# A change to a kernel

A Trainium2 kernel in raw Bass. Each change is traced through the code before it is run; then its result is given, and at the end why.

## The inputs

From the reference program:

~~~python
kernel_name = 'mk_macaron_d1_jaxref_r8_b13800'
_drawn_inputs = setup_inputs
def setup_inputs(seed: int=0):
    np.random.seed(seed)
    _w = jnp.asarray
    def _L0_attn_setup():
        import math
        import jax, jax.numpy as jnp
        import numpy as np
        HEADS = 16
        key = jax.random.key(seed)
        k1, k2, k3, k4, k5 = jax.random.split(key, 5)
        B, S, D = (2, 256, 128)
        return {'x': jax.random.normal(k1, (B, S, D), dtype=jnp.float32), 'Wqkv': jax.random.normal(k2, (3 * D, D), dtype=jnp.float32) * (1.0 / math.sqrt(D)), 'bqkv': jax.random.normal(k3, (3 * D,), dtype=jnp.float32) * 0.02, 'Wo': jax.random.normal(k4, (D, D), dtype=jnp.float32) * (1.0 / math.sqrt(D)), 'bo': jax.random.normal(k5, (D,), dtype=jnp.float32) * 0.02}
    _L0_attn_in = _L0_attn_setup()
    def _L0_ffn_setup():
        import jax, jax.numpy as jnp
        import numpy as np
        D_MODEL = 128
        D_MLP = 512
        N_EXPERTS = 8
        TOP_K = 2
        BATCH = 1
        POS = 256
        key = jax.random.key(seed)
        k0, k1, k2, k3, k4 = jax.random.split(key, 5)
        s = 0.02
        x = jax.random.normal(k0, (BATCH, POS, D_MODEL), jnp.float32)
        W_gate = jax.random.normal(k1, (D_MODEL, N_EXPERTS), jnp.float32) * s
        We_gate = jax.random.normal(k2, (N_EXPERTS, D_MODEL, D_MLP), jnp.float32) * s
        We_in = jax.random.normal(k3, (N_EXPERTS, D_MODEL, D_MLP), jnp.float32) * s
        We_out = jax.random.normal(k4, (N_EXPERTS, D_MLP, D_MODEL), jnp.float32) * s
        return {'x': x, 'W_gate': W_gate, 'We_gate': We_gate, 'We_in': We_in, 'We_out': We_out}
    _L0_ffn_in = _L0_ffn_setup()
    _d = {'L0_attn_x': _L0_attn_in['x'], 'L0_attn_Wqkv': _L0_attn_in['Wqkv'], 'L0_attn_bqkv': _L0_attn_in['bqkv'], 'L0_attn_Wo': _L0_attn_in['Wo'], 'L0_attn_bo': _L0_attn_in['bo'], 'L0_ffn_W_gate': _L0_ffn_in['W_gate'], 'L0_ffn_We_gate': _L0_ffn_in['We_gate'], 'L0_ffn_We_in': _L0_ffn_in['We_in'], 'L0_ffn_We_out': _L0_ffn_in['We_out']}
    _x0 = _d['L0_attn_x']
    _d['L0_attn_x'] = jax.random.normal(jax.random.fold_in(jax.random.key(seed), 1), (4, 512, 128), dtype=_x0.dtype)
    del _x0
    return _d
def setup_inputs(seed=0):
    import zlib
    import numpy as np
    out = dict(_drawn_inputs(seed))
    spreads = {}
    factors = {'L0_attn_bqkv': 5.671,
     'L0_attn_bo': 2.837,
     'L0_ffn_W_gate': 8.0,
     'L0_ffn_We_gate': 7.041,
     'L0_ffn_We_in': 7.02,
     'L0_ffn_We_out': 7.017}
    for name, (base, spread) in spreads.items():
        noise = np.random.default_rng([zlib.crc32(name.encode()), seed]).standard_normal(out[name].shape)
        drawn = base * np.exp(spread * noise) if base else spread * noise
        out[name] = jnp.asarray(drawn.astype(out[name].dtype))
    for name, factor in factors.items():
        out[name] = (out[name] * factor).astype(out[name].dtype)
    return out
~~~

## The kernel

This version passes the check below. Parts that the changes do not touch are left out, as marked.

~~~python
import concourse.bass as bass
from concourse import mybir
from contextlib import ExitStack
B, S, D = 4, 512, 128
HEADS, HD = 16, 8
F, E = 512, 8
P = 128
TILES = B * S // P
SLOTS = -(-(2 * TILES + E - 1) // 4) * 4
BLK = S // HEADS
NB = P // BLK
G = D // HD
GC = P // BLK
NC = G // GC
KROWS = 3 * HD
WE = 3072
EPS = 1e-5
def tile_no(it, c):
    return c if it is None else it * 4 + c
def half_no(it, c):
    return c // 2 if it is None else it * 2 + c // 2
def quarter_no(it, c):
    return c // 4 if it is None else it + c // 4
def wait(eng, sem, value):
    if isinstance(value, int) and value <= 0:
        return
    eng.wait_ge(sem, value)
def wait_apart(eng, sem, value, ready):
    value = value if isinstance(value, int) else eng.snap(value)
    eng.wait_ge(ready, 1)
    eng.wait_ge(sem, value)
def macaron_kernel(nc, x_in, w_gate_up, w_down, w_att, w_router, b_qk, b_v, b_o, out,
                   slot_x, slot_y, qk_hop, max_hop, att_hop):
    f32, f32r, bf16 = mybir.dt.float32, mybir.dt.float32r, mybir.dt.bfloat16
    i32, u32 = mybir.dt.int32, mybir.dt.uint32
    ALU = mybir.AluOpType
    ACT = mybir.ActivationFunctionType
    X = mybir.AxisListType.X
    ds = bass.ds
    ctx = ExitStack()
    with ctx:
        def sb(name, shape, dt=f32):
            return ctx.enter_context(nc.sbuf_tensor(name, shape, dt))
        def ps(name, shape):
            return ctx.enter_context(nc.psum_tensor(name, shape, f32))
        def sem(name):
            return ctx.enter_context(nc.semaphore(name))
        x_sb = sb("x_sb", [P, TILES, D])
        w_exp = sb("w_exp", [P, E, WE], f32r)
        big = sb("big", [P, 8192])
        stack = sb("stack", [P, 4096], f32r)
        xn_v = sb("xn_v", [P, TILES * D])
        qz = sb("qz", [P, NB, S], f32r)
        kz = sb("kz", [P, NB, S], f32r)
        xT_split = sb("xT_split", [P, 512], f32r)
# ... lines 56 to 62 left out
        ident = sb("ident", [P, P])
# ... lines 64 to 67 left out
        slot_j = sb("slot_j", [1, SLOTS])
        before = sb("before", [P, E, E])
        halves = sb("halves", [P, 3, TILES])
        carrier = sb("carrier", [P, 1])
        st6 = sb("st6", [P, TILES + 1, 6])
        mv = sb("mv", [P, TILES + 1, 2])
        rs = sb("rs", [P, TILES + 1, 4])
# ... lines 75 to 92 left out
        posf = sb("posf", [P, TILES, 2])
        pos = sb("pos", [P, TILES, 2], u32)
        wts = sb("wts", [P, TILES, 2])
        pos_now = sb("pos_now", [P, 2, 2], u32)
        yg = sb("yg", [P, 2, 2, D])
        xn_t = sb("xn_t", [P, 2, D])
        xa_f = sb("xa_f", [P, P])
# ... lines 100 to 110 left out
        cmp = o_sb[:, 2 * P:3 * P].rearrange("p (e n) -> p e n", e=E)
        yB = oB
        xn_all = xn_v[:, :].rearrange("p (n d) -> p n d", n=TILES)
        v_st = xn_v[:, :].rearrange("p (r b c d) -> p r b c d", r=4, b=NB, c=NC)
        stage = big[:, 0:4 * 1536].rearrange("p (r c) -> p r c", r=4)
        zeros = big[:, 6144:7168]
        xg = big[:, 0:512].rearrange("p (r c) -> p r c", r=4)
        s_act = big[:, 512:1536].rearrange("p (r c) -> p r c", r=2)
        h_act = big[:, 1536:2560].rearrange("p (r c) -> p r c", r=2)
        y_out = big[:, 2560:2816].rearrange("p (r c) -> p r c", r=2)
        prob = big[:, :].rearrange("p (a b c s) -> p a b c s", a=2, b=NB, c=2)
        hT_h = stack[:, 0:1024].rearrange("p (r c) -> p r c", r=2)
        hT_l = stack[:, 1024:2048].rearrange("p (r c) -> p r c", r=2)
# ... lines 124 to 127 left out
        def q_st(r):
            return stack[:, 1024 * r:1024 * r + S]
        def k_st(r):
            return stack[:, 1024 * r + S:1024 * r + 2 * S]
# ... lines 132 to 135 left out
        PVB = ps("PVB", [P, 512])
        MISC = ps("MISC", [P, 512])
        SB = [S0, S1]
        ST = [ST0, ST1]
# ... lines 140 to 142 left out
        xg_p = PVB[:, 0:P]
        y_p = MISC[:, 0:2 * D]
        logit_p = MISC[:, 256:512].rearrange("p (k h e) -> p k h e", k=TILES, h=2)
        x_loaded, small_loaded, w_raw = sem("x_loaded"), sem("small_loaded"), [sem(f"w_raw{i}") for i in range(4)]
        zero_ready, zeroed, hop_init = sem("zero_ready"), sem("zeroed"), sem("hop_init")
        stack_ready, pads_ready = sem("stack_ready"), sem("pads_ready")
        a_qz, a_kz, v_ones = [sem(f"a_qz{b}") for b in range(NB)], sem("a_kz"), sem("v_ones")
        const_ready, pool_step = sem("const_ready"), sem("pool_step")
        w_hi_done, w_lo_done = sem("w_hi_done"), sem("w_lo_done")
        small_hi, small_done = sem("small_hi"), sem("small_done")
        dve_step = sem("dve_step")
        class Phase:
            def __init__(self, f):
# ... lines 156 to 158 left out
                    sem(f"xhi_{f}"), sem(f"xlo_{f}"), sem(f"logit_{f}"), sem(f"lgB_{f}"))
                self.lg, self.gap, self.exp2, self.sel = (
                    sem(f"lg_{f}"), sem(f"gap_{f}"), sem(f"exp2_{f}"), sem(f"sel_{f}"))
                self.rank, self.pos, self.slotw, self.sent = (
                    sem(f"rank_{f}"), sem(f"pos_{f}"), sem(f"slotw_{f}"), sem(f"sent_{f}"))
                self.xgT, self.xgh, self.xgl, self.gate = (
                    sem(f"xgT_{f}"), sem(f"xgh_{f}"), sem(f"xgl_{f}"), sem(f"gate_{f}"))
                self.up, self.silu, self.h, self.hT = (
                    sem(f"up_{f}"), sem(f"silu_{f}"), sem(f"h_{f}"), sem(f"hT_{f}"))
                self.hTh, self.hTl, self.outp, self.yB = (
                    sem(f"hTh_{f}"), sem(f"hTl_{f}"), sem(f"outp_{f}"), sem(f"yB_{f}"))
                self.y, self.half, self.combined, self.pos_now = (
                    sem(f"y_{f}"), sem(f"half_{f}"), sem(f"combined_{f}"), sem(f"pos_now_{f}"))
                self.xg = [sem(f"xg{r}_{f}") for r in range(4)]
                self.stored = [sem(f"stored{r}_{f}") for r in range(2)]
                self.gathered = [sem(f"gathered{r}_{f}") for r in range(2)]
        ffn = [Phase(0), Phase(1)]
        a_stats, a_rstd, a_xn, a_xT, a_xah, a_xal = map(sem, (
            "a_stats", "a_rstd", "a_xn", "a_xT", "a_xah", "a_xal"))
# ... lines 178 to 183 left out
        a_st, a_exp, a_pv, a_o = sem("a_st"), sem("a_exp"), sem("a_pv"), sem("a_o")
# ... lines 185 to 187 left out
        stored_out = sem("stored_out")
        a_pool_step, a_ob, a_bn, a_rec = map(sem, ("a_pool_step", "a_ob", "a_bn", "a_rec"))
        class Steps:
            def __init__(self, eng, s):
                self.eng, self.s, self.n = eng, s, 0
            def link(self, ins):
                self.n += 1
                ins.then_inc(self.s, 1)
                self.eng.wait_ge(self.s, self.n)
        def sync_program(sp):
            sp.dma_start(x_sb[:, :, :], x_in.rearrange("(n p) d -> p n d", p=P)).then_inc(x_loaded, 16)
            sp.dma_start(w_small[:, :], w_att).then_inc(small_loaded, 16)
            sp.dma_start(bqk_sb[:, :], b_qk).then_inc(small_loaded, 16)
            sp.dma_start(bv_sb[:, :], b_v).then_inc(small_loaded, 16)
            sp.dma_start(bo_sb[:, :], b_o).then_inc(small_loaded, 16)
            def expert_weights(e):
                r = e % 4
                wait(sp, w_lo_done, e - 3)
                sp.dma_start(stage[:, r, 0:1024].rearrange("p (k f) -> p k f", k=2),
                             w_gate_up[e:e + 1].rearrange("e k p f -> p (e k) f")).then_inc(w_raw[r], 16)
                sp.dma_start(stage[:, r, 1024:1536].rearrange("p (c d) -> p c d", c=4),
                             w_down[e:e + 1].rearrange("e (c p) d -> p (e c) d", p=P)).then_inc(w_raw[r], 16)
            for e in range(4):
                expert_weights(e)
            sp.wait_ge(stack_ready, 1)
            for r in range(2):
                sp.dma_start(qk_hop[r].rearrange("k p s -> p k s"),
                             stack[:, 0:2 * S].rearrange("p (k s) -> p k s", k=2).bitcast(f32)).then_inc(hop_init, 16)
            sp.wait_ge(zero_ready, 1)
            for a in range(0, SLOTS, 8):
                sp.dma_start(slot_x[a * P:(a + 8) * P, :].rearrange("(n p) d -> p n d", p=P),
                             zeros.rearrange("p (n d) -> p n d", d=D)).then_inc(zeroed, 16)
            for e in range(4, E):
                expert_weights(e)
            sp.wait_ge(hop_init, 32)
            slots_sp(sp, 0)
            attention_sp(sp)
            slots_sp(sp, 1)
            q = ffn[1]
            with sp.Fori(0, TILES // 4) as it:
                sp.wait_ge(q.combined, it * 4 + 4)
                sp.dma_start(out.rearrange("(n p) d -> p n d", p=P)[:, ds(it * 4, 4), :],
                             x_sb[:, ds(it * 4, 4), :]).then_inc(stored_out, 16)
            sp.wait_ge(stored_out, 16 * (TILES // 4))
        def slots_sp(sp, f):
            q = ffn[f]
            def load(it, c):
                j, r = tile_no(it, c), c % 4
                wait(sp, q.xgT, j - 3 if not isinstance(j, int) or j >= 4 else 0)
                sp.dma_start(xg[:, r, :], slot_x[ds(j * P, P), :]).then_inc(q.xg[r], 16)
            def store(it, c):
                j, r = tile_no(it, c), c % 2
                sp.wait_ge(q.y, j + 1)
                sp.dma_start(slot_y[ds(j * P, P), :], y_out[:, r, :]).then_inc(q.stored[r], 16)
            sp.wait_ge(q.sent, 16 * 2 * TILES)
            if f == 0:
                sp.wait_ge(w_lo_done, E)
            else:
                sp.wait_ge(a_pv, 2 * TILES)
            ahead = 7
            for c in range(ahead):
                load(None, c)
            with sp.Fori(0, SLOTS // 4 - 2) as it:
                for c in range(4):
                    load(it, c + ahead)
                    store(it, c)
            for c in range(SLOTS - 8, SLOTS):
                if c + ahead < SLOTS:
                    load(None, c + ahead)
                store(None, c)
        def attention_sp(sp):
            def qk_write(it, c):
                n = tile_no(it, c)
                sp.wait_ge(a_qkl, n + 1)
                rows = qk_hop[c % 2].rearrange("k (b r) (g t) -> k (r g) b t", b=NB, g=G)
                for k, part, h in ((0, 0, 0), (0, 1, 1), (0, 2, 0), (1, 0, 0), (1, 1, 0), (1, 2, 1)):
                    sp.dma_start(rows[k, P * part:P * (part + 1)],
                                 qk_hl[:, k, h, :].rearrange("p (b t) -> p b t", t=BLK).bitcast(f32)).then_inc(a_hop, 16)
            def qk_read(it, c):
                n, r = tile_no(it, c), c % 4
                sp.wait_ge(a_hop, n * 96 + 96)
                wait(sp, a_st, n * 8 - 24 if not isinstance(n, int) or n >= 4 else 0)
                sp.dma_start(stack[:, 1024 * r:1024 * (r + 1)].rearrange("p (k s) -> p k s", k=2).bitcast(f32),
                             qk_hop[c % 2].rearrange("k p s -> p k s")).then_inc(a_stacked[r], 16)
            def fill_qz(it, c, b):
                n = tile_no(it, c)
                wait(sp, a_s, n * 16 + NC * b - 12)
                sp.dma_start(qz[32 * b:32 * b + KROWS, b, :].bitcast(f32), qk_hop[c % 2, 0, 32 * b:32 * b + KROWS, :])\
                    .then_inc(a_qz[b], 16)
            def max_write(it, c):
                if it is not None or c > 0:
                    sp.wait_ge(a_mrow[(c - 1) % 4], quarter_no(it, c - 1) * 64 + 64)
                sp.wait_ge(a_negm, tile_no(it, c) + 1)
                sp.dma_start(max_hop, neg_m[:, :].bitcast(f32)).then_inc(a_mhop, 16)
            def max_read(it, c):
                n, r = tile_no(it, c), c % 4
                sp.wait_ge(a_mhop, n * 16 + 16)
                for b in range(NB):
                    row = 32 * b + KROWS
                    sp.dma_start(q_st(r)[row:row + 1, :].bitcast(f32),
                                 max_hop[NC * b:NC * (b + 1), :].rearrange("(o a) s -> o (a s)", o=1))\
                        .then_inc(a_mrow[r], 16)
            def out_hop(it, c):
                n = tile_no(it, c)
                sp.wait_ge(a_o, n + 1)
                sp.dma_start(att_hop, o_sb[:, :]).then_inc(a_ohop, 16)
                sp.wait_ge(a_ohop, n * 16 + 16)
                wait(sp, a_vals, n)
                src = att_hop.rearrange("(b k d) (g t) -> k (d g) b t", b=NB, k=4, g=G)
                for k in range(2):
                    sp.dma_start(nd[:, k, :].rearrange("p (b t) -> p b t", b=NB), src[k]).then_inc(a_nd, 16)
            def turn(it, c):
                ok = lambda n: it is not None or 0 <= n < TILES
                if ok(c + 2):
                    fill_qz(it, c + 2, 3)
                if ok(c + 3):
                    qk_write(it, c + 3)
                if ok(c + 1):
                    max_write(it, c + 1)
                if ok(c + 1):
                    max_read(it, c + 1)
                if ok(c + 3):
                    qk_read(it, c + 3)
                if ok(c - 1):
                    out_hop(it, c - 1)
                if ok(c + 3):
                    for b in range(3):
                        fill_qz(it, c + 3, b)
            for_turns(sp, turn)
        def for_turns(eng, turn):
            for c in range(-4, 2):
                turn(None, c)
            with eng.Fori(0, 2) as it:
                for c in range(2, 6):
                    turn(it, c)
            for c in range(10, TILES + 2):
                turn(None, c)
        def gpsimd_program(pool):
# ... lines 326 to 339 left out
                      allow_small_or_imprecise_dtypes=True)
            pool.iota(thr[:, :], pattern=[[P, TILES]], base=0, channel_multiplier=0,
                      allow_small_or_imprecise_dtypes=True)
            pool.iota(slot_j[:, :], pattern=[[1, SLOTS]], base=0, channel_multiplier=0,
                      allow_small_or_imprecise_dtypes=True).then_inc(const_ready, 1)
            pool.wait_ge(const_ready, 1)
            for f in range(2):
                if f == 0:
                    rstd_pool(pool, st, f, 0)
                rstd_pool(pool, st, f, 1)
                if f == 0:
                    pool.memset(stack[:, 0:S].bitcast(f32), 0.0)
                    pool.memset(stack[:, S:2 * S].bitcast(f32), 1.0).then_inc(stack_ready, 1)
                    pool.memset(zeros, 0.0).then_inc(zero_ready, 1)
                    pool.memset(qz[:, :, :].bitcast(f32), 0.0)
                    pool.memset(kz[:, :, :].bitcast(f32), 0.0).then_inc(pads_ready, 1)
                    pool.wait_ge(zeroed, 16 * (SLOTS // 8))
                scatter_pool(pool, f)
                if f == 0:
                    attention_pool(pool, st)
            q = ffn[1]
            for r in range(2):
                pool.wait_ge(q.stored[r], 16 * SLOTS // 2)
            for c in range(2):
                gather(pool, 1, c, 1, c)
            with pool.Fori(1, TILES // 2) as it:
                for c in range(2):
                    gather(pool, 1, it * 2 + c, it + 1, c)
        def rstd_chain(pool, link, m, r):
            c = [halves[:, k, 0:m.shape[1]] for k in range(3)]
            link(pool.tensor_tensor(out=r[:, :, 1], in0=m[:, :, 1], in1=c[2], op=ALU.add))
            link(pool.tensor_tensor(out=r[:, :, 0], in0=r[:, :, 1], in1=c[0], op=ALU.pow))
            link(pool.tensor_tensor(out=r[:, :, 2], in0=r[:, :, 0], in1=r[:, :, 0], op=ALU.mult))
            link(pool.tensor_tensor(out=r[:, :, 2], in0=r[:, :, 2], in1=r[:, :, 1], op=ALU.mult))
            link(pool.tensor_tensor(out=r[:, :, 2], in0=r[:, :, 2], in1=c[0], op=ALU.mult))
            link(pool.tensor_tensor(out=r[:, :, 2], in0=r[:, :, 2], in1=c[1], op=ALU.add))
            return pool.tensor_tensor(out=r[:, :, 3], in0=r[:, :, 2], in1=r[:, :, 0], op=ALU.mult)
        GROUPS = TILES // 4
        BATCHES = ((0, GROUPS - 1), (GROUPS - 1, GROUPS))
        def rstd_pool(pool, st, f, batch):
            q = ffn[f]
            first, last = BATCHES[batch]
            pool.wait_ge(q.stats, last)
            rstd_chain(pool, st.link, mv[:, 4 * first:4 * last, :], rs[:, 4 * first:4 * last, :]).then_inc(q.rstd, 1)
        def scatter_pool(pool, f):
            q = ffn[f]
            pool.wait_ge(q.pos, 1)
            for n in range(TILES):
                for k in range(2):
                    pool.indirect_dma_start(slot_x, bass.IndirectOffsetOnAxis(ap=pos[:, n, k:k + 1], axis=0),
                                            xn_all[:, n, :], None).then_inc(q.sent, 16)
        def gather(pool, f, n, turn_no, r):
            q = ffn[f]
            wait(pool, q.combined, n - 1)
            pool.tensor_copy(out=pos_now[:, r, :], in_=pos[:, ds(n, 1), :].rearrange("p a k -> p (a k)"))\
                .then_inc(q.pos_now, 1)
            pool.wait_ge(q.pos_now, n + 1)
            pool.tensor_tensor(out=carrier[:, :], in0=halves[:, 0, 0:1], in1=halves[:, 0, 0:1], op=ALU.add)
            for k in range(2):
                pool.indirect_dma_start(yg[:, r, k, :], None, slot_y,
                                        bass.IndirectOffsetOnAxis(ap=pos_now[:, r, k:k + 1], axis=0))\
                    .then_inc(q.gathered[r], 16)
        def attention_pool(pool, st):
            q = ffn[0]
            pool.wait_ge(q.sent, 16 * 2 * TILES)
            pool.memset(v_st[:, :, :, :, :], 1.0).then_inc(v_ones, 1)
            for r in range(2):
                pool.wait_ge(q.stored[r], 16 * SLOTS // 2)
            def rest(it, c):
                n = tile_no(it, c)
                pool.wait_ge(a_stats, n + 1)
                steps = [0]
                def link(ins):
                    steps[0] += 1
                    ins.then_inc(a_pool_step, 1)
                    pool.wait_ge(a_pool_step, n * 6 + steps[0])
                rstd_chain(pool, link, mv[:, TILES:TILES + 1, :], rs[:, TILES:TILES + 1, :]).then_inc(a_rstd, 1)
            def normalise(it, c):
                n = tile_no(it, c)
                pool.wait_ge(a_rec, n + 1)
                wait(pool, a_vl, n)
                pool.tensor_tensor(out=vals[:, :], in0=nd[:, 0, :], in1=nd[:, 1, :], op=ALU.mult).then_inc(a_vals, 1)
            def residual(it, c):
                n = tile_no(it, c)
                pool.wait_ge(a_oA, n + 1)
                xt = x_sb[:, ds(n, 1), :].rearrange("p a d -> p (a d)")
                pool.tensor_tensor(out=oA[:, :], in0=oA[:, :], in1=bo_sb[:, :], op=ALU.add).then_inc(a_ob, 1)
                pool.wait_ge(a_ob, n + 1)
                pool.tensor_tensor(out=xt, in0=xt, in1=oA[:, :], op=ALU.add).then_inc(a_x, 1)
            def turn(it, c):
                ok = lambda n: it is not None or 0 <= n < TILES
                if it is None and c == TILES:
                    rstd_pool(pool, st, 1, 0)
                if ok(c - 2):
                    normalise(it, c - 2)
                if ok(c + 4):
                    rest(it, c + 4)
                if ok(c - 2):
                    residual(it, c - 2)
                if ok(c + 5):
                    gather(pool, 0, tile_no(it, c + 5), half_no(it, c + 5) + 1, (c + 5) % 2)
            gather(pool, 0, 0, 1, 0)
            for_turns(pool, turn)
        def scalar_program(act):
            act.wait_ge(small_loaded, 64)
            act.activation(w_qk[:, :, 0, :], w_small[:, 0:2 * D].rearrange("p (k d) -> p k d", k=2), ACT.Copy).then_inc(small_hi, 1)
            act.activation(w_o[:, 0:D], w_small[:, 2 * D:3 * D], ACT.Copy).then_inc(small_hi, 1)
            act.activation(w_r[:, 0:E], w_small[:, 4 * D:4 * D + E], ACT.Copy).then_inc(small_hi, 1)
            for f in range(2):
                if f == 0:
                    split_act(act, f, 0)
                split_act(act, f, 1)
                route_act(act, f)
                if f == 0:
                    with act.Fori(0, E // 4) as it:
                        for r in range(4):
                            act.wait_ge(w_raw[r], it * 32 + 32)
                            we = w_exp[:, ds(it * 4 + r, 1), :].rearrange("p a c -> p (a c)")
                            act.activation(we[:, 0:2048].rearrange("p (k h f) -> p k h f", k=2, h=2)[:, :, 0, :],
                                           stage[:, r, 0:1024].rearrange("p (k f) -> p k f", k=2), ACT.Copy)
                            act.activation(we[:, 2048:3072].rearrange("p (c h d) -> p c h d", c=4, h=2)[:, :, 0, :],
                                           stage[:, r, 1024:1536].rearrange("p (c d) -> p c d", c=4), ACT.Copy).then_inc(w_hi_done, 1)
                slots_act(act, f)
                if f == 0:
                    attention_act(act)
# ... lines 465 to 577 left out
        def vector_program(dve):
            st = Steps(dve, dve_step)
            for f in range(2):
# ... lines 581 to 592 left out
                else:
                    dve.wait_ge(a_x, TILES)
                    stats_dve(dve, st, GROUPS - 1).then_inc(ffn[1].stats, 1)
                norm_dve(dve, f, 1)
                route_dve(dve, st, f)
# ... lines 598 to 609 left out
                if f == 0:
                    attention_dve(dve, st)
            q = ffn[1]
            with dve.Fori(0, TILES // 2) as it:
                for c in range(2):
                    for k in range(2):
                        combine(dve, 1, it * 2 + c, it + 1, c, k)
        def combine(dve, f, n, turn_no, r, k):
            q = ffn[f]
            if k == 0:
                dve.wait_ge(q.gathered[r], turn_no * 32)
            else:
                dve.wait_ge(q.half, n + 1)
            xt = x_sb[:, ds(n, 1), :].rearrange("p a d -> p (a d)")
            w = wts[:, ds(n, 1), :].rearrange("p a k -> p (a k)")
            dve.scalar_tensor_tensor(out=xt, in0=yg[:, r, k, :], scalar=w[:, k:k + 1], in1=xt, op0=ALU.mult, op1=ALU.add)\
                .then_inc(q.combined if k else q.half, 1)
        def stats_dve(dve, st, i):
            for k in range(4):
                ins = dve.bn_stats(st6[:, 4 * i + k, :], x_sb[:, 4 * i + k, :])
            st.link(ins)
            for k in range(4):
                ins = dve.bn_aggr(mv[:, 4 * i + k, :], st6[:, 4 * i + k, :])
            return ins
        def norm_dve(dve, f, batch):
# ... lines 635 to 637 left out
            for i in range(first, last + 1):
                if i < last:
                    for k in range(4):
                        n = 4 * i + k
                        ins = dve.tensor_scalar(out=xn_all[:, n, :], in0=x_sb[:, n, :], scalar1=mv[:, n, 0:1],
                                                scalar2=rs[:, n, 3:4], op0=ALU.subtract, op1=ALU.mult)
                    ins.then_inc(q.xn, 1)
                if i > first:
                    r = (i - 1) % 2
                    dve.wait_ge(q.xhi, i)
                    dve.tensor_tensor(xr_l[r], SB[r][:, :], xr_h[r].bitcast(f32), ALU.subtract).then_inc(q.xlo, 1)
        def route_dve(dve, st, f):
            q = ffn[f]
            link = st.link
            dve.wait_ge(q.lgB, 1)
            dve.tensor_tensor(lg[:, :, :], logit_p[:, :, 0, :], lgB[:, :, :], ALU.add).then_inc(q.lg, 1)
            dve.wait_ge(q.lg, 1)
            te = [P, TILES, E]
# ... lines 656 to 667 left out
            dve.tensor_tensor(e2[:, :], m2[:, :], m1[:, :], ALU.subtract).then_inc(q.gap, 1)
            dve.tensor_tensor(sel[:, :, :], one1[:, :, :], one2[:, :, :], ALU.add).then_inc(q.sel, 1)
            dve.wait_ge(q.exp2, 1)
            link(dve.tensor_scalar(out=kk[:, :], in0=e2[:, :], scalar1=1.0, scalar2=2.0, op0=ALU.add, op1=ALU.mult))
# ... lines 672 to 719 left out
            def combined(it, c, k):
                combine(dve, 0, tile_no(it, c), half_no(it, c) + 1, c % 2, k)
            def stats(it, c):
                n = tile_no(it, c)
                wait_apart(dve, ffn[0].combined, n + 1, const_ready)
                dve.bn_stats(st6[:, TILES, :], x_sb[:, ds(n, 1), :].rearrange("p a d -> p (a d)")).then_inc(a_bn, 1)
            def moments(it, c):
                wait_apart(dve, a_bn, tile_no(it, c) + 1, const_ready)
                dve.bn_aggr(mv[:, TILES, :], st6[:, TILES, :]).then_inc(a_stats, 1)
# ... lines 729 to 760 left out
            def reciprocals(it, c):
                n = tile_no(it, c)
                dve.wait_ge(a_nd, n * 32 + 32)
                dve.reciprocal(nd[:, 1, :], nd[:, 1, :]).then_inc(a_rec, 1)
# ... lines 765 to 814 left out
        def logits_pe(pe, f, batch):
            q = ffn[f]
            first, last = BATCHES[batch]
            for i in range(first, last + 1):
                if i < last:
                    pe.wait_ge(q.xn, i + 1)
                    wait(pe, q.xlo, i - 1)
                    for k in range(4):
                        ins = pe.transpose(SB[i % 2][:, P * k:P * (k + 1)], xn_all[:, 4 * i + k, :], ident[:, :])
                    ins.then_inc(q.xT, 1)
                if i > first:
                    pe.wait_ge(q.xlo, i)
# ... lines 827 to 834 left out
        def route_pe(pe, f):
# ... lines 836 to 844 left out
            for n in range(TILES):
                ins = pe.matmul(MISC[:, P:P + E], ones_b[:, :], flat[:, E * n:E * n + E], start=(n == 0), stop=(n == TILES - 1))
            ins.then_inc(q.rank, 1)
        def slots_pe(pe, f):
            q = ffn[f]
            pe.wait_ge(q.slotw, 1)
            pe.wait_ge(w_lo_done, E)
            flat = w_exp[:, :, :].rearrange("p e c -> p (e c)")
            w_col = {}
            def turn(it, c):
# ... lines 855 to 864 left out
                    wait(pe, q.xgl, j + 1)
                if ok(c + 1):
                    pe.wait_ge(q.xg[(c + 1) % 4], quarter_no(it, c + 1) * 16 + 16)
                    pe.transpose(xg_p, xg[:, (c + 1) % 4, :], ident[:, :]).then_inc(q.xgT, 1)
                if ok(c):
                    xh, xl = xg_h[:, c % 2, :], xg_l[:, c % 2, :]
                    for dst, free, done, base in ((gate_p[c % 2], q.silu, q.gate, 0), (up_p[c % 2], q.h, q.up, 1024)):
                        wait(pe, free, j - 1)
                        pe.matmul(dst, xh, flat[:, ds(w_up + base, F)], start=True, stop=False)
                        pe.matmul(dst, xh, flat[:, ds(w_up + (base + F), F)], start=False, stop=False)
                        pe.matmul(dst, xl, flat[:, ds(w_up + base, F)], start=False, stop=True).then_inc(done, 1)
                if ok(c - 1):
                    pe.wait_ge(q.h, j)
# ... lines 878 to 893 left out
            def cols(t, b, c=None):
                t = t[:, b, :]
                return t if c is None else t[:, P * c:P * (c + 1)]
# ... lines 897 to 1002 left out
_OUT_SHAPE = (B, S, D)
def kernel(**inputs):
# ... lines 1005 to 1026 left out
    aps = {k: nc.dram_tensor(k, v.shape, f32, kind="ExternalInput").ap() for k, v in arrays.items()}
    out = nc.dram_tensor("out", (B * S, D), f32, kind="ExternalOutput").ap()
    scratch = [nc.dram_tensor(n, s, f32, kind="Internal").ap() for n, s in (
        ("slot_x", (SLOTS * P, D)), ("slot_y", (SLOTS * P, D)), ("qk_hop", (2, 2, P, S)),
        ("max_hop", (NB * NC, P)), ("att_hop", (P, S)))]
    macaron_kernel(nc, aps["in_x"], aps["in_w_gate_up"], aps["in_w_down"], aps["in_w_att"], None,
                   aps["in_b_qk"], aps["in_b_v"], aps["in_b_o"], out, *scratch)
    r = run(nc, [arrays], core_ids=[0])
    return r.results[0]["out"].reshape(_OUT_SHAPE)
~~~

## The check

Each version is built for the chip and then run in the instruction-level simulator with its race detector on. The run must end, and the outputs must be finite and agree with the reference within bounds. A version can fail by a data race, a semaphore race, a deadlock, NaN or inf, wrong values, a read of memory that it has not written, or a refusal by the build. The simulator fills memory that was never written with NaN and refuses most reads of bytes that still belong to an earlier tile.

## Change 1, to the kernel above

~~~diff
--- before.py
+++ after.py
@@ -15,6 +15,8 @@
 KROWS = 3 * HD
 WE = 3072
 EPS = 1e-5
+ROW = D + 2
+DUMP = 2 * B * S
 def tile_no(it, c):
     return c if it is None else it * 4 + c
 def half_no(it, c):
@@ -30,7 +32,7 @@
     eng.wait_ge(ready, 1)
     eng.wait_ge(sem, value)
 def macaron_kernel(nc, x_in, w_gate_up, w_down, w_att, w_router, b_qk, b_v, b_o, out,
-                   slot_x, slot_y, qk_hop, max_hop, att_hop):
+                   slot_x, y_tok, qk_hop, max_hop, att_hop):
     f32, f32r, bf16 = mybir.dt.float32, mybir.dt.float32r, mybir.dt.bfloat16
     i32, u32 = mybir.dt.int32, mybir.dt.uint32
     ALU = mybir.AluOpType
@@ -49,7 +51,7 @@
         w_exp = sb("w_exp", [P, E, WE], f32r)
         big = sb("big", [P, 8192])
         stack = sb("stack", [P, 4096], f32r)
-        xn_v = sb("xn_v", [P, TILES * D])
+        xn_v = sb("xn_v", [P, TILES * ROW])
         qz = sb("qz", [P, NB, S], f32r)
         kz = sb("kz", [P, NB, S], f32r)
         xT_split = sb("xT_split", [P, 512], f32r)
@@ -68,7 +70,7 @@
         slot_j = sb("slot_j", [1, SLOTS])
         before = sb("before", [P, E, E])
         halves = sb("halves", [P, 3, TILES])
-        carrier = sb("carrier", [P, 1])
+        carrier = sb("carrier", [P, 4])
         st6 = sb("st6", [P, TILES + 1, 6])
         mv = sb("mv", [P, TILES + 1, 2])
         rs = sb("rs", [P, TILES + 1, 4])
@@ -93,7 +95,10 @@
         posf = sb("posf", [P, TILES, 2])
         pos = sb("pos", [P, TILES, 2], u32)
         wts = sb("wts", [P, TILES, 2])
-        pos_now = sb("pos_now", [P, 2, 2], u32)
+        ids = sb("ids", [P, TILES])
+        dump = sb("dump", [P, 1])
+        row_f = sb("row_f", [P, 4])
+        row_now = sb("row_now", [P, 4], u32)
         yg = sb("yg", [P, 2, 2, D])
         xn_t = sb("xn_t", [P, 2, D])
         xa_f = sb("xa_f", [P, P])
@@ -111,13 +116,14 @@
         cmp = o_sb[:, 2 * P:3 * P].rearrange("p (e n) -> p e n", e=E)
         yB = oB
         xn_all = xn_v[:, :].rearrange("p (n d) -> p n d", n=TILES)
-        v_st = xn_v[:, :].rearrange("p (r b c d) -> p r b c d", r=4, b=NB, c=NC)
+        v_st = xn_v[:, 0:TILES * D].rearrange("p (r b c d) -> p r b c d", r=4, b=NB, c=NC)
         stage = big[:, 0:4 * 1536].rearrange("p (r c) -> p r c", r=4)
-        zeros = big[:, 6144:7168]
-        xg = big[:, 0:512].rearrange("p (r c) -> p r c", r=4)
-        s_act = big[:, 512:1536].rearrange("p (r c) -> p r c", r=2)
-        h_act = big[:, 1536:2560].rearrange("p (r c) -> p r c", r=2)
-        y_out = big[:, 2560:2816].rearrange("p (r c) -> p r c", r=2)
+        zeros = big[:, 6144:6144 + 8 * ROW]
+        xg = big[:, 0:4 * ROW].rearrange("p (r c) -> p r c", r=4)
+        s_act = big[:, 1024:2048].rearrange("p (r c) -> p r c", r=2)
+        h_act = big[:, 2048:3072].rearrange("p (r c) -> p r c", r=2)
+        y_out = big[:, 3072:3328].rearrange("p (r c) -> p r c", r=2)
+        y_all = big[:, 4096:8192].rearrange("p (n k d) -> p n k d", n=TILES, k=2)
         prob = big[:, :].rearrange("p (a b c s) -> p a b c s", a=2, b=NB, c=2)
         hT_h = stack[:, 0:1024].rearrange("p (r c) -> p r c", r=2)
         hT_l = stack[:, 1024:2048].rearrange("p (r c) -> p r c", r=2)
@@ -144,8 +150,7 @@
         y_p = MISC[:, 0:2 * D]
         logit_p = MISC[:, 256:512].rearrange("p (k h e) -> p k h e", k=TILES, h=2)
         x_loaded, small_loaded, w_raw = sem("x_loaded"), sem("small_loaded"), [sem(f"w_raw{i}") for i in range(4)]
-        zero_ready, zeroed, hop_init = sem("zero_ready"), sem("zeroed"), sem("hop_init")
-        stack_ready, pads_ready = sem("stack_ready"), sem("pads_ready")
+        init_ready, zeroed, hop_init = sem("init_ready"), [sem("zeroed0"), sem("zeroed1")], sem("hop_init")
         a_qz, a_kz, v_ones = [sem(f"a_qz{b}") for b in range(NB)], sem("a_kz"), sem("v_ones")
         const_ready, pool_step = sem("const_ready"), sem("pool_step")
         w_hi_done, w_lo_done = sem("w_hi_done"), sem("w_lo_done")
@@ -159,19 +164,21 @@
                     sem(f"xhi_{f}"), sem(f"xlo_{f}"), sem(f"logit_{f}"), sem(f"lgB_{f}"))
                 self.lg, self.gap, self.exp2, self.sel = (
                     sem(f"lg_{f}"), sem(f"gap_{f}"), sem(f"exp2_{f}"), sem(f"sel_{f}"))
-                self.rank, self.pos, self.slotw, self.sent = (
-                    sem(f"rank_{f}"), sem(f"pos_{f}"), sem(f"slotw_{f}"), sem(f"sent_{f}"))
+                self.rank, self.pos, self.slotw = (
+                    sem(f"rank_{f}"), sem(f"pos_{f}"), sem(f"slotw_{f}"))
                 self.xgT, self.xgh, self.xgl, self.gate = (
                     sem(f"xgT_{f}"), sem(f"xgh_{f}"), sem(f"xgl_{f}"), sem(f"gate_{f}"))
                 self.up, self.silu, self.h, self.hT = (
                     sem(f"up_{f}"), sem(f"silu_{f}"), sem(f"h_{f}"), sem(f"hT_{f}"))
                 self.hTh, self.hTl, self.outp, self.yB = (
                     sem(f"hTh_{f}"), sem(f"hTl_{f}"), sem(f"outp_{f}"), sem(f"yB_{f}"))
-                self.y, self.half, self.combined, self.pos_now = (
-                    sem(f"y_{f}"), sem(f"half_{f}"), sem(f"combined_{f}"), sem(f"pos_now_{f}"))
+                self.y, self.half, self.combined = (
+                    sem(f"y_{f}"), sem(f"half_{f}"), sem(f"combined_{f}"))
                 self.xg = [sem(f"xg{r}_{f}") for r in range(4)]
                 self.stored = [sem(f"stored{r}_{f}") for r in range(2)]
-                self.gathered = [sem(f"gathered{r}_{f}") for r in range(2)]
+                self.gathered = [sem(f"gathered{r}_{f}") for r in range(2 + 2 * f)]
+                self.sent = [sem(f"sent{r}_{f}") for r in range(3)]
+                self.id_sum, self.row_now, self.second = sem(f"id_sum_{f}"), sem(f"row_now_{f}"), sem(f"second_{f}")
         ffn = [Phase(0), Phase(1)]
         a_stats, a_rstd, a_xn, a_xT, a_xah, a_xal = map(sem, (
             "a_stats", "a_rstd", "a_xn", "a_xT", "a_xah", "a_xal"))
@@ -209,53 +216,62 @@
                              w_down[e:e + 1].rearrange("e (c p) d -> p (e c) d", p=P)).then_inc(w_raw[r], 16)
             for e in range(4):
                 expert_weights(e)
-            sp.wait_ge(stack_ready, 1)
+            sp.wait_ge(init_ready, 1)
             for r in range(2):
                 sp.dma_start(qk_hop[r].rearrange("k p s -> p k s"),
                              stack[:, 0:2 * S].rearrange("p (k s) -> p k s", k=2).bitcast(f32)).then_inc(hop_init, 16)
-            sp.wait_ge(zero_ready, 1)
-            for a in range(0, SLOTS, 8):
-                sp.dma_start(slot_x[a * P:(a + 8) * P, :].rearrange("(n p) d -> p n d", p=P),
-                             zeros.rearrange("p (n d) -> p n d", d=D)).then_inc(zeroed, 16)
+            sp.wait_ge(init_ready, 2)
+            zero_slots(sp, 0)
             for e in range(4, E):
                 expert_weights(e)
+            zero_slots(sp, 1)
             sp.wait_ge(hop_init, 32)
             slots_sp(sp, 0)
             attention_sp(sp)
             slots_sp(sp, 1)
             q = ffn[1]
-            with sp.Fori(0, TILES // 4) as it:
-                sp.wait_ge(q.combined, it * 4 + 4)
-                sp.dma_start(out.rearrange("(n p) d -> p n d", p=P)[:, ds(it * 4, 4), :],
-                             x_sb[:, ds(it * 4, 4), :]).then_inc(stored_out, 16)
-            sp.wait_ge(stored_out, 16 * (TILES // 4))
+            for r in range(2):
+                sp.wait_ge(q.stored[r], 16 * SLOTS // 2)
+            for i in range(4):
+                for k in range(2):
+                    sp.dma_start(y_all[:, 4 * i:4 * i + 4, k, :],
+                                 y_tok[k * B * S + 4 * i * P:k * B * S + 4 * (i + 1) * P, :].rearrange("(n p) d -> p n d", p=P))\
+                        .then_inc(q.gathered[i], 16)
+            for i in range(4):
+                sp.wait_ge(q.combined, 4 * i + 4)
+                sp.dma_start(out.rearrange("(n p) d -> p n d", p=P)[:, 4 * i:4 * i + 4, :],
+                             x_sb[:, 4 * i:4 * i + 4, :]).then_inc(stored_out, 16)
+            sp.wait_ge(stored_out, 16 * 4)
+        def zero_slots(sp, f):
+            for a in range(0, SLOTS, 8):
+                sp.dma_start(slot_x[f][a * P:(a + 8) * P, :].rearrange("(n p) d -> p n d", p=P),
+                             zeros.rearrange("p (n d) -> p n d", d=ROW)).then_inc(zeroed[f], 16)
         def slots_sp(sp, f):
             q = ffn[f]
             def load(it, c):
                 j, r = tile_no(it, c), c % 4
-                wait(sp, q.xgT, j - 3 if not isinstance(j, int) or j >= 4 else 0)
-                sp.dma_start(xg[:, r, :], slot_x[ds(j * P, P), :]).then_inc(q.xg[r], 16)
-            def store(it, c):
-                j, r = tile_no(it, c), c % 2
-                sp.wait_ge(q.y, j + 1)
-                sp.dma_start(slot_y[ds(j * P, P), :], y_out[:, r, :]).then_inc(q.stored[r], 16)
-            sp.wait_ge(q.sent, 16 * 2 * TILES)
+                free = j - 3 if not isinstance(j, int) or j >= 4 else 0
+                wait(sp, q.xgT, free)
+                wait(sp, q.row_now, free)
+                sp.dma_start(xg[:, r, :], slot_x[f][ds(j * P, P), :]).then_inc(q.xg[r], 16)
+            for r in range(3):
+                sp.wait_ge(q.sent[r], 16 * (TILES if r == 2 else TILES // 2))
             if f == 0:
                 sp.wait_ge(w_lo_done, E)
+                sp.wait_ge(zeroed[1], 16 * (SLOTS // 8))
             else:
                 sp.wait_ge(a_pv, 2 * TILES)
-            ahead = 7
-            for c in range(ahead):
+            for c in range(4):
                 load(None, c)
-            with sp.Fori(0, SLOTS // 4 - 2) as it:
+            with sp.Fori(0, SLOTS // 4 - 1) as it:
                 for c in range(4):
-                    load(it, c + ahead)
-                    store(it, c)
-            for c in range(SLOTS - 8, SLOTS):
-                if c + ahead < SLOTS:
-                    load(None, c + ahead)
-                store(None, c)
+                    load(it, c + 4)
         def attention_sp(sp):
+            def results(it, c):
+                n, r = tile_no(it, c), c % 2
+                wait(sp, ffn[0].combined, n - 1)
+                sp.dma_start(yg[:, r, :, :], y_tok[0:DUMP, :].rearrange("(k n p) d -> n p k d", k=2, p=P)[ds(n, 1)]
+                             .rearrange("n p k d -> p (n k) d")).then_inc(ffn[0].gathered[r], 16)
             def qk_write(it, c):
                 n = tile_no(it, c)
                 sp.wait_ge(a_qkl, n + 1)
@@ -300,6 +316,8 @@
                 ok = lambda n: it is not None or 0 <= n < TILES
                 if ok(c + 2):
                     fill_qz(it, c + 2, 3)
+                if ok(c + 5):
+                    results(it, c + 5)
                 if ok(c + 3):
                     qk_write(it, c + 3)
                 if ok(c + 1):
@@ -313,6 +331,9 @@
                 if ok(c + 3):
                     for b in range(3):
                         fill_qz(it, c + 3, b)
+            for r in range(2):
+                sp.wait_ge(ffn[0].stored[r], 16 * SLOTS // 2)
+            results(None, 0)
             for_turns(sp, turn)
         def for_turns(eng, turn):
             for c in range(-4, 2):
@@ -340,6 +361,9 @@
                       allow_small_or_imprecise_dtypes=True)
             pool.iota(thr[:, :], pattern=[[P, TILES]], base=0, channel_multiplier=0,
                       allow_small_or_imprecise_dtypes=True)
+            pool.iota(ids[:, :], pattern=[[P, TILES]], base=-DUMP, channel_multiplier=1,
+                      allow_small_or_imprecise_dtypes=True)
+            pool.memset(dump[:, :], float(DUMP))
             pool.iota(slot_j[:, :], pattern=[[1, SLOTS]], base=0, channel_multiplier=0,
                       allow_small_or_imprecise_dtypes=True).then_inc(const_ready, 1)
             pool.wait_ge(const_ready, 1)
@@ -349,22 +373,15 @@
                 rstd_pool(pool, st, f, 1)
                 if f == 0:
                     pool.memset(stack[:, 0:S].bitcast(f32), 0.0)
-                    pool.memset(stack[:, S:2 * S].bitcast(f32), 1.0).then_inc(stack_ready, 1)
-                    pool.memset(zeros, 0.0).then_inc(zero_ready, 1)
+                    pool.memset(stack[:, S:2 * S].bitcast(f32), 1.0).then_inc(init_ready, 1)
+                    pool.memset(zeros, 0.0).then_inc(init_ready, 1)
                     pool.memset(qz[:, :, :].bitcast(f32), 0.0)
-                    pool.memset(kz[:, :, :].bitcast(f32), 0.0).then_inc(pads_ready, 1)
-                    pool.wait_ge(zeroed, 16 * (SLOTS // 8))
+                    pool.memset(kz[:, :, :].bitcast(f32), 0.0)
+                pool.wait_ge(zeroed[f], 16 * (SLOTS // 8))
                 scatter_pool(pool, f)
+                slots_pool(pool, f)
                 if f == 0:
                     attention_pool(pool, st)
-            q = ffn[1]
-            for r in range(2):
-                pool.wait_ge(q.stored[r], 16 * SLOTS // 2)
-            for c in range(2):
-                gather(pool, 1, c, 1, c)
-            with pool.Fori(1, TILES // 2) as it:
-                for c in range(2):
-                    gather(pool, 1, it * 2 + c, it + 1, c)
         def rstd_chain(pool, link, m, r):
             c = [halves[:, k, 0:m.shape[1]] for k in range(3)]
             link(pool.tensor_tensor(out=r[:, :, 1], in0=m[:, :, 1], in1=c[2], op=ALU.add))
@@ -383,28 +400,55 @@
             rstd_chain(pool, st.link, mv[:, 4 * first:4 * last, :], rs[:, 4 * first:4 * last, :]).then_inc(q.rstd, 1)
         def scatter_pool(pool, f):
             q = ffn[f]
+            if f == 1:
+                pool.wait_ge(a_pv, 2 * TILES)
+            pool.tensor_copy(out=xn_all[:, :, D:D + 1], in_=ids[:, :].unsqueeze(2))
+            pool.memset(xn_all[:, :, D + 1:ROW], 0.0).then_inc(q.second, 1)
+            pool.wait_ge(q.second, 1)
             pool.wait_ge(q.pos, 1)
-            for n in range(TILES):
-                for k in range(2):
-                    pool.indirect_dma_start(slot_x, bass.IndirectOffsetOnAxis(ap=pos[:, n, k:k + 1], axis=0),
-                                            xn_all[:, n, :], None).then_inc(q.sent, 16)
-        def gather(pool, f, n, turn_no, r):
-            q = ffn[f]
-            wait(pool, q.combined, n - 1)
-            pool.tensor_copy(out=pos_now[:, r, :], in_=pos[:, ds(n, 1), :].rearrange("p a k -> p (a k)"))\
-                .then_inc(q.pos_now, 1)
-            pool.wait_ge(q.pos_now, n + 1)
-            pool.tensor_tensor(out=carrier[:, :], in0=halves[:, 0, 0:1], in1=halves[:, 0, 0:1], op=ALU.add)
             for k in range(2):
-                pool.indirect_dma_start(yg[:, r, k, :], None, slot_y,
-                                        bass.IndirectOffsetOnAxis(ap=pos_now[:, r, k:k + 1], axis=0))\
-                    .then_inc(q.gathered[r], 16)
+                for h in range(2):
+                    tiles = slice(8 * h, 8 * h + 8)
+                    if k == 1:
+                        pool.wait_ge(q.sent[h], 16 * 8)
+                        pool.memset(xn_all[:, tiles, D + 1:ROW], float(B * S)).then_inc(q.second, 1)
+                        pool.wait_ge(q.second, h + 2)
+                    for n in range(8 * h, 8 * h + 8):
+                        pool.indirect_dma_start(slot_x[f], bass.IndirectOffsetOnAxis(ap=pos[:, n, k:k + 1], axis=0),
+                                                xn_all[:, n, :], None).then_inc(q.sent[2 if k else h], 16)
+        def slots_pool(pool, f):
+            q = ffn[f]
+            def rows(it, c):
+                j, r = tile_no(it, c), c % 4
+                pool.wait_ge(q.xg[r], quarter_no(it, c) * 16 + 16)
+                pool.tensor_tensor(out=row_f[:, r:r + 1], in0=xg[:, r, D:D + 1], in1=xg[:, r, D + 1:ROW], op=ALU.add)\
+                    .then_inc(q.id_sum, 1)
+                pool.wait_ge(q.id_sum, j * 2 + 1)
+                pool.tensor_tensor(out=row_f[:, r:r + 1], in0=row_f[:, r:r + 1], in1=dump[:, :], op=ALU.add)\
+                    .then_inc(q.id_sum, 1)
+                pool.wait_ge(q.id_sum, j * 2 + 2)
+                pool.tensor_copy(out=row_now[:, r:r + 1], in_=row_f[:, r:r + 1]).then_inc(q.row_now, 1)
+            def send(it, c):
+                j, r = tile_no(it, c), c % 4
+                pool.wait_ge(q.y, j + 1)
+                pool.tensor_tensor(out=carrier[:, r:r + 1], in0=halves[:, 0, 0:1], in1=halves[:, 0, 0:1], op=ALU.add)
+                pool.indirect_dma_start(y_tok, bass.IndirectOffsetOnAxis(ap=row_now[:, r:r + 1], axis=0),
+                                        y_out[:, c % 2, :], None).then_inc(q.stored[c % 2], 16)
+            for c in range(4):
+                rows(None, c)
+            with pool.Fori(0, SLOTS // 4 - 1) as it:
+                for c in range(4):
+                    send(it, c)
+                    pool.wait_ge(q.stored[c % 2], half_no(it, c) * 16 + 16)
+                    rows(it, c + 4)
+            for c in range(SLOTS - 4, SLOTS):
+                if c > SLOTS - 4:
+                    pool.wait_ge(q.stored[(c - 1) % 2], (c - 1) // 2 * 16 + 16)
+                send(None, c)
         def attention_pool(pool, st):
-            q = ffn[0]
-            pool.wait_ge(q.sent, 16 * 2 * TILES)
+            for r in range(3):
+                pool.wait_ge(ffn[0].sent[r], 16 * (TILES if r == 2 else TILES // 2))
             pool.memset(v_st[:, :, :, :, :], 1.0).then_inc(v_ones, 1)
-            for r in range(2):
-                pool.wait_ge(q.stored[r], 16 * SLOTS // 2)
             def rest(it, c):
                 n = tile_no(it, c)
                 pool.wait_ge(a_stats, n + 1)
@@ -436,9 +480,6 @@
                     rest(it, c + 4)
                 if ok(c - 2):
                     residual(it, c - 2)
-                if ok(c + 5):
-                    gather(pool, 0, tile_no(it, c + 5), half_no(it, c + 5) + 1, (c + 5) % 2)
-            gather(pool, 0, 0, 1, 0)
             for_turns(pool, turn)
         def scalar_program(act):
             act.wait_ge(small_loaded, 64)
@@ -610,19 +651,18 @@
                 if f == 0:
                     attention_dve(dve, st)
             q = ffn[1]
-            with dve.Fori(0, TILES // 2) as it:
-                for c in range(2):
-                    for k in range(2):
-                        combine(dve, 1, it * 2 + c, it + 1, c, k)
+            for n in range(TILES):
+                for k in range(2):
+                    combine(dve, 1, n, 2, n // 4, k)
         def combine(dve, f, n, turn_no, r, k):
             q = ffn[f]
             if k == 0:
-                dve.wait_ge(q.gathered[r], turn_no * 32)
+                dve.wait_ge(q.gathered[r], turn_no * 16)
             else:
                 dve.wait_ge(q.half, n + 1)
             xt = x_sb[:, ds(n, 1), :].rearrange("p a d -> p (a d)")
             w = wts[:, ds(n, 1), :].rearrange("p a k -> p (a k)")
-            dve.scalar_tensor_tensor(out=xt, in0=yg[:, r, k, :], scalar=w[:, k:k + 1], in1=xt, op0=ALU.mult, op1=ALU.add)\
+            dve.scalar_tensor_tensor(out=xt, in0=yg[:, r, k, :] if f == 0 else y_all[:, ds(n, 1), k, :].rearrange("p a d -> p (a d)"), scalar=w[:, k:k + 1], in1=xt, op0=ALU.mult, op1=ALU.add)\
                 .then_inc(q.combined if k else q.half, 1)
         def stats_dve(dve, st, i):
             for k in range(4):
@@ -639,7 +679,7 @@
                 if i < last:
                     for k in range(4):
                         n = 4 * i + k
-                        ins = dve.tensor_scalar(out=xn_all[:, n, :], in0=x_sb[:, n, :], scalar1=mv[:, n, 0:1],
+                        ins = dve.tensor_scalar(out=xn_all[:, n, 0:D], in0=x_sb[:, n, :], scalar1=mv[:, n, 0:1],
                                                 scalar2=rs[:, n, 3:4], op0=ALU.subtract, op1=ALU.mult)
                     ins.then_inc(q.xn, 1)
                 if i > first:
@@ -820,7 +860,7 @@
                     pe.wait_ge(q.xn, i + 1)
                     wait(pe, q.xlo, i - 1)
                     for k in range(4):
-                        ins = pe.transpose(SB[i % 2][:, P * k:P * (k + 1)], xn_all[:, 4 * i + k, :], ident[:, :])
+                        ins = pe.transpose(SB[i % 2][:, P * k:P * (k + 1)], xn_all[:, 4 * i + k, 0:D], ident[:, :])
                     ins.then_inc(q.xT, 1)
                 if i > first:
                     pe.wait_ge(q.xlo, i)
@@ -865,7 +905,7 @@
                     wait(pe, q.xgl, j + 1)
                 if ok(c + 1):
                     pe.wait_ge(q.xg[(c + 1) % 4], quarter_no(it, c + 1) * 16 + 16)
-                    pe.transpose(xg_p, xg[:, (c + 1) % 4, :], ident[:, :]).then_inc(q.xgT, 1)
+                    pe.transpose(xg_p, xg[:, (c + 1) % 4, 0:D], ident[:, :]).then_inc(q.xgT, 1)
                 if ok(c):
                     xh, xl = xg_h[:, c % 2, :], xg_l[:, c % 2, :]
                     for dst, free, done, base in ((gate_p[c % 2], q.silu, q.gate, 0), (up_p[c % 2], q.h, q.up, 1024)):
@@ -1027,9 +1067,9 @@
     aps = {k: nc.dram_tensor(k, v.shape, f32, kind="ExternalInput").ap() for k, v in arrays.items()}
     out = nc.dram_tensor("out", (B * S, D), f32, kind="ExternalOutput").ap()
     scratch = [nc.dram_tensor(n, s, f32, kind="Internal").ap() for n, s in (
-        ("slot_x", (SLOTS * P, D)), ("slot_y", (SLOTS * P, D)), ("qk_hop", (2, 2, P, S)),
+        ("slot_x0", (SLOTS * P, ROW)), ("slot_x1", (SLOTS * P, ROW)), ("y_tok", (DUMP + P, D)), ("qk_hop", (2, 2, P, S)),
         ("max_hop", (NB * NC, P)), ("att_hop", (P, S)))]
     macaron_kernel(nc, aps["in_x"], aps["in_w_gate_up"], aps["in_w_down"], aps["in_w_att"], None,
-                   aps["in_b_qk"], aps["in_b_v"], aps["in_b_o"], out, *scratch)
+                   aps["in_b_qk"], aps["in_b_v"], aps["in_b_o"], out, scratch[0:2], *scratch[2:])
     r = run(nc, [arrays], core_ids=[0])
     return r.results[0]["out"].reshape(_OUT_SHAPE)
~~~

### Trace

1. Hunks in order.
 - Constants: `ROW = 130`, `DUMP = 4096`. The signature takes `slot_x` as a pair, and `y_tok` replaces `slot_y`.
 - `xn_v` grows to 16*130 = 2080 columns, `carrier` to 4. New: `ids`, `dump`, `row_f`, `row_now`. `pos_now` goes.
 - Views: `v_st` takes columns 0:2048, `zeros` 6144:7184, `xg` 0:520, `s_act` 1024:2048, `h_act` 2048:3072, `y_out` 3072:3328, `y_all` 4096:8192.
 - Semaphores: `init_ready`, `zeroed[2]`, `sent[3]`, `id_sum`, `row_now`, `second`; `gathered` is 2 or 4. `stack_ready`, `zero_ready`, `pads_ready` and `pos_now` go.
 - SP: two zero fills, loads only, `results`, and a bulk read of `y_tok` in phase 1.
 - Pool: ids go into the scattered rows. `slots_pool` sends results by token. `gather` is gone.
 - DVE and PE: views cut to `0:D`. The final combine is unrolled and reads `y_all`.
 - Host: new DRAM shapes.

2. Constants. TILES = 16 and SLOTS = ceil(39/4)*4 = 40. NB = 4, GC = 4, G = 16, NC = 4. `v_st` has 4*4*4*32 = 2048 elements, which the slice gives. `y_all` has 16*2*128 = 4096. `zeros` has 8*130 = 1040, ending at 7184 of 8192. `stage` ends at 6144, so the late second fill still reads zeros while experts 4 to 7 load.

3. Zero fill. Each phase issues 5 DMAs, giving 80. Pool waits `zeroed[f]` at `16 * (SLOTS // 8)` = 80. Could SP block in `expert_weights(4)` while Pool waits? Pool needs only `zeroed[0]`, issued earlier. SP waits `zeroed[1]` before slots 0, hence before attention's `prob` can cover `zeros`. `init_ready` reaches 1 after the stack memsets and 2 after zeros, from one engine in order. Closed.

4. The removed `pads_ready` has no printed wait. The qz and kz memsets precede the memset carrying `q.second`, and `pool.wait_ge(q.second, 1)` comes before any scatter. SP then waits `sent` before it reaches `fill_qz`, so the pads are ordered before fills.

5. Scatter. `ids` = 128n + p - 4096, behind `const_ready` on Pool. For k = 0 the last column is 0 and `second` is 1. Half 0 puts 8*16 = 128 on `sent[0]`, half 1 puts 128 on `sent[1]`. For k = 1, h = 0 waits `sent[0]` at 128 before the memset to 2048 and waits `second` at 2; h = 1 waits 128 and then 3. `sent[2]` ends at 256. SP and `attention_pool` wait 128, 128, 256. Does the memset overwrite a column still being read? The full-count wait on `sent[h]` closes it, as the Trainium skill's DMA page says only the full increment means the data has landed.

6. Row numbers. k = 0 gives token - 4096 + 0 + 4096 = token. k = 1 gives token + 2048. A padding slot is all zeros, so 0 + 0 + 4096 = 4096, inside `y_tok` of 4224 rows. All values are exact in fp32. All 4096 rows that are read get written.

7. Padding rows in one send share destination row 4096. The Trainium skill's DMA page warns that duplicates in one indirect scatter keep only one writer. Does any reader take that row? `results` reads `y_tok[0:DUMP]` and the bulk reads end at k*2048 + 2048 = 4096, so none does. Across sends, order is needed too: in the loop `send(it, c)` is followed by a wait at `half_no*16 + 16`. For j = 0 that is 16 on `stored[0]`; for j = 17 it is 144 on `stored[1]`; j = 35 gives 288. In the tail, c = 37 waits `stored[0]` at 304 (19 even sends), c = 38 waits `stored[1]` at 304, c = 39 waits `stored[0]` at 320. Sends are serial.

8. Ring of `xg`. Loads 0 to 3 go free. Load 4 waits `xgT` and `row_now` at 1, load 21 at 18, load 39 at 36. Both readers of tile j-4 are done, and both have passed their `q.xg[r]` wait before the next increment. `row_now[:, r]` is rewritten by rows(j+4) only after send j's completion wait. `id_sum` waits 2j+1 and 2j+2 match two increments per tile. Operands are SBUF, legal for Pool.

9. Does the slot pipeline close a cycle? Send j needs `q.y` at j+1. That needs loads up to about j+3, and rows are prefetched four ahead. Load j+4 needs transpose j and rows j, both earlier. No printed cycle. The y writer's wait on `stored` lies in left-out lines; counts per parity are the same as before.

10. `results`. Counts: n = 0 before the turns, c+5 = 1..6, then 7..14 in the loop, then 15. Each n posts one DMA, 16, and `combine` waits `turn_no * 16` with half_no + 1, which matches. Reuse of `yg[r]` waits `combined` >= n-1, meaning tile n-2 is done. On SP at turn c the wait is `combined` >= c+4, and the very next `qk_write(c+3)` needs tile c+3 combined anyway. Could DVE need results earlier than SP issues them, behind `fill_qz(c+2, 3)`? Pool's `rest(c+4)` shows that tile c+4 is wanted at turn c, and its load is issued at SP turn c-1. DVE's own order is left out; if it takes c+5 before the row maxima of c+1, a cycle is possible.

11. Access patterns. `"n p k d -> p (n k) d"` after `ds(n, 1)` and `y_all[:, ds(n, 1), k, :]` into `(a d)` merge a dimension of size 1 whose stride does not match. The element order is well defined since the dimension has one entry. How the builder takes it is not shown.

12. Phase 1 overlap in `xn_v`. Tile 11 of the normalised rows now spans 1430..1557, while `v_st` slot 3 begins at 1536; formerly tiles 0..11 ended at 1535. Does the early batch of `norm_dve` overwrite slot 3 while tile 15's values are read? Its place in `attention_dve` and its waits are left out. Slot 2 (tile 14) already overlapped batch 0 before. Slot 3 is safe if the norm comes after `reciprocals(15)`, which waits `a_nd` for n = 15 and hence `a_o` at 16. This cannot be decided from print. Pool's own id columns wait `a_pv` at 32.

13. Phase 1 end. SP waits `stored` at 320 on both, then 8 reads post 32 on each `gathered[i]`; `combine(dve, 1, n, 2, n // 4, k)` waits 32. `y_all` overlaps neither xg, s, h nor y_out, and `prob` readers are done by `a_pv` at 32. Outputs wait `combined` at 4, 8, 12, 16, and the last wait is 64. Phase 1 writes to `y_tok` follow phase 0's reads through combine, the attention residual and the routing.

14. Attention's `prob` over `y_out` and `xg`: SP waits `stored` at 320 before any `qk_write`, so sends and row reads are finished.

15. Space and semaphores. SBUF grows by roughly 0.2 KiB per partition. Semaphores grow by -1 - 4 + 2 + 6 + 6 = 9.

16. Weighing. No certain fault in the printed lines. The riskiest new access is the token scatter into `y_tok` with its repeated dump row; the per-send wait on `stored` orders separate sends, and readers stop at `DUMP`. What remains is the 22-column overlap of step 12, a possible race. Behind it come the order of the DVE turn and the size-1 merges. The forecast is a pass.

Verdict before the run: it passes the check (chance of passing: 70 in 100).

### Result

The version failed with a data race.

~~~text
RaceCondition: Single-core race (core 0)
READ(row_now) without proper synchronization with prior op WRITE(row_now) which is Pool instruction #266, but this READ is only synchronized with Pool instructions through #265.
Prior Instruction I-1079 :  PL TensorCopy wait:S[id_sum_0]>=R[Pool_tmp_1076] out=[dt.uint32@row_now_set+3:[[4, 128], [1, 1]]] in=[dt.float32@row_f_set+3:[[4, 128], [1, 1]]]  update:S[row_now_0]++1
Current Instruction I-1104 :  PL DMACopy out=[dt.float32@y_tok_set:[[128, 4224], [1, 128]]] in=[dt.float32@big_set+3200:[[8192, 128], [1, 128]], dt.uint32@row_now_set+3:[[4, 128], [1, 1]], R[Pool_last_index_1102]] queue=qPoolDynamic mode=Copy oob_is_err=True cce_op=AluOpType.bypass single_packet=False ant_dge_precooked=False  update:S[stored1_0]+=16
~~~

## Trying a fix

The message sets I-1079, the `tensor_copy` that writes column 3 of `row_now` (Pool #266), against I-1104, the `y_tok` scatter that reads it; that read is ordered only through #265. I-1079 waits on a register, so it lies in the loop; its last run is rows(39). `pool.wait_ge(q.id_sum, j * 2 + 2)`, there 80, covers the second add, not the copy behind it. Earlier copies are covered by `id_sum` waits of later rows. After rows(39) come only the tail sends, and send(39) reads column 3 with `y_out` slot 1 (3200 = 3072 + 128). `send`, new in change 1, waits `q.y` but never `q.row_now`; the removed `gather` did wait `q.pos_now`. A repair can count copy j before scatter j; inside `send` it serves every slot of both phases.

~~~diff
--- before.py
+++ after.py
@@ -431,4 +431,5 @@
             def send(it, c):
                 j, r = tile_no(it, c), c % 4
+                pool.wait_ge(q.row_now, j + 1)
                 pool.wait_ge(q.y, j + 1)
                 pool.tensor_tensor(out=carrier[:, r:r + 1], in0=halves[:, 0, 0:1], in1=halves[:, 0, 0:1], op=ALU.add)
~~~

Each copy adds one to `row_now`, so j + 1 counts copy j; 40 is reached before send(39). The copy is issued earlier on Pool, so no cycle arises, and the later increments follow the counted ones on one engine. The wait stands before the `carrier` operation, as in the old `gather`. Phase 0 slots should then finish. Attention and phase 1 are still unproved, chiefly tile 11 of `xn_v` reaching into `v_st` slot 3 at columns 1536 to 1557. Chance of passing: 62 in 100.

The patched version passed the check.

The run confirms that waiting for copy j before scatter j removes the race, and that attention and phase 1 then finish; the patched version was not run on a chip. The patch cures the fault. Sends 0 to 38 were already ordered by later `id_sum` waits, so there the wait repeats existing order, and no part of the change is given up.

## Why change 1 failed

Issue order on Pool does not order a copy before the scatter that takes its indices. The rule comes from the message and from the Trainium skill's GPSIMD page: completion gates only what waits on the semaphore, and consecutive Pool instructions are no barrier between cores.

Before the change, `pool.wait_ge(q.pos_now, n + 1)` in `gather` supplied that order. Three sends and their waits lie between, so actual harm on a chip is unclear and not run.

The trace in hindsight. Step 8 stopped short. It said, rightly, "`row_now[:, r]` is rewritten by rows(j+4) only after send j's completion wait", which settles write after read only. It never asked what orders the copy before the send that reads it.

The printed code showed the gap: `rows` ends in `.then_inc(q.row_now, 1)`, whose only waiter was `load` on SP, and for tile 39 that wait stops at 36. Running the tail by hand, as step 7 did for `stored`, would have shown that no later wait on Pool covers the last copy. The removed `gather` was a second clue: the diff drops its wait and gives `send` no counterpart.

Step 16 ranked the dump row as the riskiest access and missed this one, so its sentence "No certain fault in the printed lines" was false. The possible race of step 12 stands on lines that the patched version keeps, and that version passed in the simulator. The counts in steps 7, 8 and 15 hold on recount.

To carry over. When a DMA takes its indices or its data from a tile that an engine wrote, the issuing engine included, find the wait that covers that write for every such DMA; a wait that counts a later instruction of the writing engine can cover it too, as the `id_sum` waits did for sends 0 to 38. Check the last one above all, where prefetching ends and later tiles' waits no longer cover it.
